# A change to a kernel

A Trainium2 kernel in raw Bass. Each change is traced through the code before it is run; then its result is given, and at the end why.

## The inputs

From the reference program:

~~~python
kernel_name = 'mk_macaron_d2_jaxref_r8_d034b1'
~~~

The reference program's inputs, by name, type and shape:

~~~text
L0_attn_x: float32 [8, 256, 128]
L0_attn_Wqkv: float32 [384, 128]
L0_attn_Wproj: float32 [128, 128]
L0_attn_bproj: float32 [128]
L0_ffn_norm_g: float32 [128]
L0_ffn_norm_b: float32 [128]
L0_ffn_slot_g: float32 [128]
L0_ffn_slot_b: float32 [128]
L0_ffn_scale: float32 [1]
L0_ffn_slot_embeds: float32 [16, 64, 128]
L0_ffn_Wg: float32 [16, 128, 256]
L0_ffn_bg: float32 [16, 256]
L0_ffn_Wu: float32 [16, 128, 256]
L0_ffn_bu: float32 [16, 256]
L0_ffn_Wd: float32 [16, 256, 128]
L0_ffn_bd: float32 [16, 128]
L1_attn_Wq: float32 [128, 128]
L1_attn_Wk: float32 [128, 128]
L1_attn_Wv: float32 [128, 128]
L1_attn_Wo: float32 [128, 128]
L1_attn_bo: float32 [128]
L1_attn_proj: float32 [16, 32, 8]
L1_ffn_w1_w: float32 [512, 128]
L1_ffn_w1_s: float32 [512]
L1_ffn_w2_w: float32 [512, 128]
L1_ffn_w2_s: float32 [512]
L1_ffn_h1_w: float32 [512, 512]
L1_ffn_h1_s: float32 [512]
L1_ffn_h2_w: float32 [512, 512]
L1_ffn_h2_s: float32 [512]
L1_ffn_w3_w: float32 [128, 512]
L1_ffn_w3_s: float32 [128]
~~~

## The kernel

This version passes the check below. Parts that the changes do not touch are left out, as marked.

~~~python
from contextlib import ExitStack
import concourse.bass as bass
import concourse.mybir as mybir
import numpy as np
ALU = mybir.AluOpType
ACT = mybir.ActivationFunctionType
F32 = mybir.dt.float32
F32R = mybir.dt.float32r
AX_X = mybir.AxisListType.X
P = 128
BATCHES, SEQ, D = 8, 256, 128
TILES = BATCHES * SEQ // P
PER = SEQ // P
EXPERTS, SLOTS, FE = 16, 64, 256
NSLOT = EXPERTS * SLOTS
ST = NSLOT // P
OW = D + 2
HEADS, HD = 16, 8
FEAT = 32
HF = HEADS * FEAT
FG = HF // P
VA = P // FEAT * HD + P // FEAT
HID = 512
HK = HID // P
CHUNK = 512
CHUNKS = BATCHES * SEQ // CHUNK
LN_EPS = 1e-5
ATT_EPS = 1e-6
QK_SCALE = HD ** -0.5
# ... lines 30 to 37 stand in the diff
    steps=BATCHES * 4, mom=BATCHES * 4)
FFN_TOTALS = dict(
    pool=BATCHES * LN_STEPS["a"], turned=BATCHES, zt=BATCHES, p1=CHUNKS * HK, p2=CHUNKS * HK, silu=CHUNKS * HK,
    ha=CHUNKS * HK, pb=CHUNKS * HK, hb=CHUNKS * HK, pc=CHUNKS * HK, hc=CHUNKS * HK, p3=CHUNKS, yt=CHUNKS, yp=CHUNKS,
    added=CHUNKS, mom=BATCHES * 4)
TOTALS = {"m0": MOE_TOTALS, "m1": MOE_TOTALS, "f0": FFN_TOTALS, "f1": FFN_TOTALS}
def as32(ap):
    return ap.bitcast(F32)
def build(nc, ins, out, stages=("m0", "la", "m1", "f0", "fa", "f1")):
    before = dict(zip(stages, ("init",) + tuple(stages[:-1])))
    with ExitStack() as ctx:
        def sb(name, shape, dtype=F32, scope=ctx):
            return scope.enter_context(nc.sbuf_tensor(name, shape, dtype))
        sems = {}
        def sem(name):
            stage, _, what = name.partition("_")
            if stage in TOTALS and what != "x":
                name = f"{stage[0]}_{what}"
            if name not in sems:
                sems[name] = ctx.enter_context(nc.semaphore(name))
            return sems[name]
# ... lines 59 to 62 left out
        def plain(eng, value):
            if isinstance(value, int):
                return value
            count = eng.to_reg(value)
            eng.wait_ge(sem("pool_const" if eng is nc.gpsimd else "dve_const"), 1)
            return count
        def reached(name, value, eng=None):
            value = value + earlier(name)
            return sem(name), value if eng is None else plain(eng, value)
        def due(value):
            return not isinstance(value, int) or value > 0
        class Steps:
            def __init__(self, name, base=0):
                self.sem, self.n = sem(name), base + earlier(name)
            def step(self):
                self.n = self.n + 1
                return 1
# ... lines 80 to 86 stand in the diff
        fresh = sb("fresh", [P, PER, 2])
        bn6 = sb("bn6", [P, 4, 6])
        rstd = sb("rstd", [P, 2, 8])
        z_in = sb("z_in", [P, 2, PER, D])
        bproj_bc = sb("bproj_bc", [P, D])
        bo_bc = sb("bo_bc", [P, D])
        headmask = sb("headmask", [P, D])
        featmask = sb("featmask", [P, VA])
        wqkv = sb("wqkv", [P, 3 * D])
        wproj = sb("wproj", [P, D])
        fw = sb("fw", [P, 4, D])
        proj_bd = sb("proj_bd", [P, HF])
        ffn_s = sb("ffn_s", [P, 4, HK])
        w3_s = sb("w3_s", [P, 2])
# ... lines 101 to 124 stand in the diff
        affine = sb("affine", [P, 2, D], F32, moe2)
        cols = sb("cols", [P, 6], F32, moe2)
        zcol = sb("zcol", [P, 2, PER], F32, moe2)
        se_stat = sb("se_stat", [P, ST, 8], F32, moe2)
        se_r = sb("se_r", [P, 2, ST], F32, moe2)
        moe3 = ExitStack()
        comb = sb("comb", [P, BATCHES, ST, SEQ], F32, moe3)
        moe3.close()
        la = ExitStack()
        la_zt = sb("la_zt", [P, 2, SEQ], F32, la)
        la_min = sb("la_min", [P, 2, 2 * SEQ], F32, la)
        la_qk = sb("la_qk", [P, 2, 2 * SEQ], F32, la)
        la_v = sb("la_v", [P, 2, PER, D + 1], F32, la)
        la_kv = sb("la_kv", [P, 2, 2, D], F32, la)
        la_o = sb("la_o", [P, 2, 2, SEQ], F32, la)
        la.close()
        moe2.close()
        moe.close()
        l1 = ExitStack()
        ffw = sb("ffw", [P, 2 * HID + 2 * HK * HID + HK * D], F32, l1)
        w1, w2 = ffw[:, 0:HID], ffw[:, HID:2 * HID]
# ... lines 146 to 152 stand in the diff
        act_b = sb("act_b", [P, HK, CHUNKS * CHUNK], F32, ffn)
        silu_out = sb("silu_out", [P, 2, CHUNK], F32, ffn)
        y_t = sb("y_t", [P, 2, CHUNK], F32, ffn)
        ffn.close()
        fa = ExitStack()
        fa_zt = sb("fa_zt", [P, 2, SEQ], F32, fa)
        fa_qkt = sb("fa_qkt", [P, 2, 2, SEQ], F32, fa)
        fa_sq = sb("fa_sq", [P, 2, 2 * SEQ], F32, fa)
        fa_c = sb("fa_c", [P, 2, 3, 4 * HEADS], F32, fa)
        fa_phi = sb("fa_phi", [P, 2, 4, HF], F32, fa)
        fa_phit = sb("fa_phit", [P, 2, PER, FG, P], F32, fa)
        fa_vaug = sb("fa_vaug", [P, 2, PER, FG, VA], F32, fa)
        fa_kv = sb("fa_kv", [P, 2, FG, VA], F32, fa)
        fa_den = sb("fa_den", [P, 2, PER * HEADS], F32, fa)
        fa_o = sb("fa_o", [P, 2, PER, D], F32, fa)
        fa_ot = sb("fa_ot", [P, 2, SEQ], F32, fa)
        fa_y = sb("fa_y", [P, 2, PER, D], F32, fa)
        fa.close()
        l1.close()
        ps = ctx.enter_context(nc.psum_tensor("ps", [P, 8, 512], F32))
        block = ctx.enter_context(nc.Block())
        def batch(b):
            return bass.ds(b * PER, PER) if not isinstance(b, int) else slice(b * PER, b * PER + PER)
        def looped(eng, step, first, last):
            pairs = (last - first) // 2
# ... lines 178 to 184 left out
        def store_slots(copy, j, p, k):
            for h in range(2):
                col = (h ^ p) * 512 + h * SLOTS
                dst = expert_io[:, 1 + 4 * k:5 + 4 * k, :]
                dst = dst[:, :, j * P + col:j * P + col + SLOTS] if isinstance(j, int) else dst[:, :, bass.ds(j * P + col, SLOTS)]
                last = copy(dst, ps[:, 6 + k, :].rearrange("p (t h s) -> p t h s", t=4, h=2)[:, :, h, :])
            return last
        @block.sync
        def _(sp):
            sp.dma_start(ident[:], ins["ident"]).then_inc(sem("ld_const"), 16)
# ... lines 195 to 203 left out
            for dst, name in ((wqkv, "wqkv"), (wproj, "wproj"), (headmask, "headmask"), (featmask, "featmask"),
                              (proj_bd, "proj_bd"), (w3_s[:, 0:1], "w3_s")):
                sp.dma_start(dst[:] if dst is not w3_s else dst, ins[name]).then_inc(sem("ld_w"), 16)
# ... lines 207 to 210 left out
            for st in stages:
# ... lines 212 to 223 left out
                if st == "f0":
                    if "m1" in stages:
                        sp.wait_ge(*reached("m1_slots", BATCHES))
                    sp.dma_start(ffw[:], ins["ffw"]).then_inc(sem("ld_ffw"), 16)
            last = stages[-1]
            view = out.rearrange("(t p) d -> p t d", p=P)
            for c in range(CHUNKS):
                sp.wait_ge(sem(f"{last}_x"), 2 * c + 2)
# ... lines 232 to 234 left out
        def _(pool):
# ... lines 236 to 238 left out
            def slot_norm():
                pool.wait_ge(sem("se_moments"), ST)
                go = Steps("se_pool")
                pool.tensor_scalar(se_r[:, 0, :], se_stat[:, :, 7], LN_EPS, None, ALU.add).then_inc(go.sem, go.step())
                pool.wait_ge(go.sem, plain(pool, go.n))
                pool.tensor_tensor(se_r[:, 1, :], se_r[:, 0, :], half_power[:, 0:ST], ALU.pow).then_inc(go.sem, go.step())
                pool.wait_ge(go.sem, plain(pool, go.n))
                for t in range(ST):
                    row = logits[:, 1, 0, t * D:t * D + D]
                    pool.tensor_scalar(row, row, se_stat[:, t, 6:7], se_r[:, 1, t:t + 1],
                                       ALU.subtract, ALU.mult).then_inc(sem("se_norm"), 1)
            def norm(st, b, p):
# ... lines 251 to 253 left out
                go = Steps(f"{st}_pool", b * LN_STEPS[key])
# ... lines 255 to 257 left out
                pool.wait_ge(go.sem, plain(pool, go.n))
                pool.tensor_tensor(r[:, 2:4], r[:, 0:2], half_power[:, 0:2], ALU.pow).then_inc(go.sem, go.step())
                pool.wait_ge(go.sem, plain(pool, go.n))
                scale = r[:, 2:4]
                if moe_ln:
                    pool.tensor_tensor(r[:, 4:6], scale, scale, ALU.mult).then_inc(go.sem, go.step())
                    pool.wait_ge(go.sem, plain(pool, go.n))
                    pool.tensor_tensor(r[:, 0:2], r[:, 4:6], var, ALU.mult).then_inc(go.sem, go.step())
                    pool.wait_ge(go.sem, plain(pool, go.n))
                    pool.tensor_scalar(r[:, 4:6], r[:, 0:2], LN_EPS, None, ALU.add).then_inc(go.sem, go.step())
                    pool.wait_ge(go.sem, plain(pool, go.n))
                    pool.tensor_tensor(r[:, 0:2], r[:, 4:6], half_power[:, 0:2], ALU.pow).then_inc(go.sem, go.step())
                    pool.wait_ge(go.sem, plain(pool, go.n))
                    pool.tensor_tensor(r[:, 6:8], r[:, 0:2], scale, ALU.mult).then_inc(go.sem, go.step())
                    pool.wait_ge(go.sem, plain(pool, go.n))
                    scale = r[:, 6:8]
                if due(b - 1):
                    pool.wait_ge(*reached(f"{st}_turned", b - 1, pool))
                if isinstance(b, int) and b == 0 and before[st] != "init":
                    pool.wait_ge(*reached(f"{before[st]}_turned", BATCHES, pool))
                pool.tensor_tensor(z_in[:, p], x[:, batch(b), :],
                                          moments[:, batch(b), 0:1].broadcast_to([P, PER, D]), ALU.subtract).then_inc(go.sem, go.step())
                pool.wait_ge(go.sem, plain(pool, go.n))
                pool.tensor_tensor(z_in[:, p], z_in[:, p], scale.unsqueeze(2).broadcast_to([P, PER, D]), ALU.mult).then_inc(go.sem, go.step())
                if moe_ln:
                    pool.wait_ge(go.sem, plain(pool, go.n))
                    pool.tensor_tensor(z_in[:, p], z_in[:, p],
                                              affine[:, 0:1, :].broadcast_to([P, PER, D]), ALU.mult).then_inc(go.sem, go.step())
                    pool.wait_ge(go.sem, plain(pool, go.n))
                    pool.tensor_tensor(z_in[:, p], z_in[:, p],
                                              affine[:, 1:2, :].broadcast_to([P, PER, D]), ALU.add).then_inc(go.sem, go.step())
            def moe_pool(st):
                def keep(b, p):
                    if due(b - 1):
# ... lines 292 to 332 stand in the diff
                looped(pool, step, 1, BATCHES - 3)
                step(BATCHES - 3, 2, 1)
                step(BATCHES - 2, 3, 0, False)
            for st in stages:
                if st == "m0":
                    slot_norm()
                if st[0] == "m":
                    pool.wait_ge(sem("ld_affine"), 16)
                    moe_pool(st)
                else:
                    all_batches(pool, lambda b, j, p: norm(st, b, p))
        @block.tensor
        def _(pe):
            def turn(dst, src):
                return pe.transpose(dst, src, ident[:])
            def three(dst, a_hi, a_lo, b_hi, b_lo, start, stop):
                pe.matmul(dst, a_hi, b_lo, start=start, stop=False, skip_group_check=True)
                pe.matmul(dst, a_lo, b_hi, start=False, stop=False, skip_group_check=True)
                return pe.matmul(dst, a_hi, b_hi, start=False, stop=stop, skip_group_check=True)
# ... lines 352 to 357 left out
            def moe_tensor(st):
                ROW0, ROW1 = 4, 6
                def tokens(b, p):
                    if due((b - 1) * 2):
                        pe.wait_ge(*reached(f"{st}_sub", (b - 1) * 2))
                    turn_batch(st, b, p, ROW0)
                def rows(b, p):
                    pe.wait_ge(*reached(f"{st}_zthi", b + 1))
                    pe.wait_ge(*reached(f"{st}_ztlo", b + 1))
                    for i in range(PER):
                        if i == 1:
                            if due(b - 1):
                                pe.wait_ge(*reached(f"{st}_slots_a", b - 1))
                            if due(b - 1):
                                pe.wait_ge(*reached(f"{st}_slots_b", b - 1))
                        for h in range(2):
                            cut = slice(h * 512, h * 512 + 512)
                            mm = three(ps[:, (ROW0, ROW1)[i] + h, :], zt_hi[:, p, i * P:i * P + P], zt_lo[:, p, i * P:i * P + P],
                                       se_hi[:, p, cut], se_lo[:, p, cut], True, True)
                        mm.then_inc(sem(f"{st}_rows"), 1)
                def columns(b, p, ks):
                    for k in ks:
                        if due((b - 1) * 4 + (k + 1)):
                            pe.wait_ge(*reached(f"{st}_comb", (b - 1) * 4 + (k + 1)))
                        for h in range(2):
                            t = 2 * k + h
                            cut = slice(t * P, t * P + P)
                            mm = three(ps[:, k, h * SEQ:h * SEQ + SEQ], se_hi[:, p, cut], se_lo[:, p, cut],
# ... lines 386 to 404 stand in the diff
                    pe.wait_ge(*reached(f"{st}_disp", b * 2 + 2))
                    pe.wait_ge(*reached(f"{st}_kept", b + 1))
                    for h in range(2):
                        for i in range(PER):
                            mm = pe.matmul(ps[:, ROW1 + h, :], z_slots[:, p, i, :], logits[:, p, i, h * 512:h * 512 + 512],
                                           start=i == 0, stop=i == PER - 1)
                    mm.then_inc(sem(f"{st}_slots"), 1)
                tokens(0, 0)
                rows(0, 0)
                columns(0, 0, range(4))
                pe.wait_ge(*reached(f"{st}_copied", 1))
                shift(0, 0)
                tokens(1, 1)
                def step(b, j, p, ahead=True, last=False):
                    if not last:
                        rows(b + 1, 1 - p)
                        columns(b + 1, 1 - p, (0, 1))
                        pe.wait_ge(*reached(f"{st}_copied", b * 2 + 3))
# ... lines 423 to 433 stand in the diff
                step(BATCHES - 2, 3, 0, False)
                step(BATCHES - 1, 3, 1, False, True)
                def up(e, t, p):
                    pe.wait_ge(*reached(f"{st}_wgu{p}", (t + 1) * 16))
                    for f in range(2):
                        for which in range(2):
                            if due((e - 1) * 2 + (f + 1)):
                                pe.wait_ge(*reached(f"{st}_gelu" if which == 0 else f"{st}_h", (e - 1) * 2 + (f + 1)))
                            w0 = which * FE + f * P
                            mm = pe.matmul(ps[:, 2 * which + f, :], wx[:, p, w0:w0 + P],
                                           expert_io[:, t + 1, p * 512:p * 512 + 512] if isinstance(t, int) else
                                           expert_io[:, bass.ds(t + 1, 1), p * 512:p * 512 + 512].rearrange("p a n -> p (a n)"),
                                           start=True, stop=True)
                            mm.then_inc(sem(f"{st}_gate" if which == 0 else f"{st}_up"), 1)
                def down(e, t, p):
                    pe.wait_ge(*reached(f"{st}_wd{p}", (t + 1) * 16))
                    pe.wait_ge(*reached(f"{st}_h", e * 2 + 2))
                    if due((e - 1) * 2):
# ... lines 452 to 472 left out
                def combine(b, j, p):
                    pe.wait_ge(*reached(f"{st}_staged_a", b + 1))
                    pe.wait_ge(*reached(f"{st}_staged_b", b + 1))
                    if due(b - 1):
# ... lines 477 to 489 left out
            def linear_attention_tensor(st):
                def first(b, p):
                    B = 4 * p
                    if due(b - 1):
# ... lines 494 to 523 left out
                def step(b, j, p):
                    if not (isinstance(b, int) and b == BATCHES - 1):
                        first(b + 1, 1 - p)
                    second(b, p)
                first(0, 0)
                all_batches(pe, step)
            def ffn_tensor(st):
                def tokens(b, p):
                    if due(b - 1):
                        pe.wait_ge(*reached(f"{st}_zt", b - 1))
                    turn_batch(st, b, p, 4 + p)
                def chunk_of(t, c, k=None):
                    cut = slice(c * CHUNK, c * CHUNK + CHUNK) if isinstance(c, int) else bass.ds(c * CHUNK, CHUNK)
                    return t[:, cut] if k is None else t[:, k, cut]
                def gated(c):
                    pe.wait_ge(*reached(f"{st}_zt", c * 2 + 2))
                    flat = zt_all[:].rearrange("p b n -> p (b n)")
                    for o in range(HK):
                        r = o % 2
                        if due(c * 4 + (o - 1)):
# ... lines 544 to 546 left out
                        if due(c * 4 + (o - 1)):
# ... lines 548 to 550 left out
                def hidden(c, q, w, src, done, made):
                    for o in range(HK):
                        if due(c * 4 + (o + 1 - 8)):
# ... lines 554 to 558 left out
                def last_product(c, q):
                    if due(c - 1):
# ... lines 561 to 564 left out
                def turn_back(c, q):
                    pe.wait_ge(*reached(f"{st}_yt", c + 1))
                    if due((c - 1) * 2):
# ... lines 568 to 571 left out
                pe.wait_ge(sem("ld_ffw"), 16)
# ... lines 573 to 601 left out
            def favor_tensor(st):
                def first(b, p):
                    if due((b - 1) * 2):
# ... lines 605 to 619 left out
                    for k in range(2):
                        for i in range(PER):
                            if due((b - 1) * 4 + (2 * k + i + 1)):
# ... lines 623 to 652 left out
                def step(b, j, p):
                    second(b, p)
                    if not (isinstance(b, int) and b == BATCHES - 1):
                        pe.wait_ge(*reached(f"{st}_x", b + 1))
                        first(b + 1, 1 - p)
                first(0, 0)
                all_batches(pe, step)
            pe.wait_ge(sem("ld_const"), 16)
            if "m0" in stages:
# ... lines 662 to 665 left out
                pe.wait_ge(sem("dve_const"), 1)
# ... lines 667 to 673 left out
        def _(act):
            def moe_scalar(st):
                def tokens(b, p):
                    act.wait_ge(*reached(f"{st}_turned", b + 1))
                    act.copy(zt_hi[:, p, :], ps[:, 4, 0:SEQ]).then_inc(sem(f"{st}_zthi"), 1)
                def copies(b, p):
                    if due(b - 1):
# ... lines 681 to 685 left out
                def sums(b, p, ks):
                    for k in ks:
                        act.wait_ge(*reached(f"{st}_maxs", b * 4 + (k + 1)))
                        if due(b * 4 + (k - 1)):
                            act.wait_ge(*reached(f"{st}_zs", b * 4 + (k - 1)))
                        for h in range(2):
                            t = 2 * k + h
                            last = act.activation(junk[:, 2 * (k % 2) + h, :], ps[:, k, h * SEQ:h * SEQ + SEQ], ACT.Exp,
                                                  bias=negmax_s[:, p, t:t + 1], accum_out=zsum_s[:, p, t:t + 1])
                        last.then_inc(sem(f"{st}_zs"), 1)
                def logs(b, p):
                    act.wait_ge(*reached(f"{st}_zs", b * 4 + 4))
                    act.activation(lnz_s[:, p, :], zsum_s[:, p, :], ACT.Ln).then_inc(sem(f"{st}_lnz"), 1)
# ... lines 699 to 702 left out
                def weights(b, p):
                    for k in range(4):
                        act.wait_ge(*reached(f"{st}_shifted", b * 4 + (k + 1)))
                        dst = comb[:, b, 2 * k:2 * k + 2, :] if isinstance(b, int) else comb[:, bass.ds(b, 1), 2 * k:2 * k + 2, :].rearrange("p a t n -> p (a t) n")
                        act.activation(dst, ps[:, k, :].rearrange("p (t n) -> p t n", t=2), ACT.Exp).then_inc(sem(f"{st}_comb"), 1)
                def slots_out(b, j, p):
                    act.wait_ge(*reached(f"{st}_slots", b + 1))
                    store_slots(act.copy, j, p, 0).then_inc(sem(f"{st}_slots_a"), 1)
                act.preload_act_table_set("natural_log_exp_and_others")
                tokens(0, 0)
                copies(0, 0)
                sums(0, 0, range(4))
                logs(0, 0)
                weights(0, 0)
                tokens(1, 1)
                def step(b, j, p, ahead=True, last=False):
                    if not last:
                        copies(b + 1, 1 - p)
                        sums(b + 1, 1 - p, (0, 1))
                    dispatch(b, p)
# ... lines 723 to 732 stand in the diff
                step(BATCHES - 2, 3, 0, False)
                step(BATCHES - 1, 3, 1, False, True)
                def gelus(e, p):
                    for f in range(2):
                        act.wait_ge(*reached(f"{st}_gate", e * 2 + (f + 1)))
                        if due((e - 1) * 2 + (f + 1)):
                            act.wait_ge(*reached(f"{st}_h", (e - 1) * 2 + (f + 1)))
                        bias = bgu[:, 0, e, f:f + 1] if isinstance(e, int) else bgu[:, 0, bass.ds(e, 1), f]
                        act.activation(gate[:, f, :], ps[:, f, :], ACT.Gelu, bias=bias).then_inc(sem(f"{st}_gelu"), 1)
                gelus(0, 0)
                with act.Fori(0, ST - 1) as t:
                    gelus(t * 2 + 1, 1)
                    gelus(t * 2 + 2, 0)
                gelus(EXPERTS - 1, 1)
                def stage(b, j, p):
                    if due((b - 1) * 2):
                        act.wait_ge(*reached(f"{st}_combined", (b - 1) * 2))
# ... lines 750 to 763 left out
            def ffn_scalar(st):
                def chunk_of(t, c, o):
                    return t[:, o, c * CHUNK:c * CHUNK + CHUNK] if isinstance(c, int) else t[:, o, bass.ds(c * CHUNK, CHUNK)]
                def tokens(b, p):
                    act.wait_ge(*reached(f"{st}_turned", b + 1))
                    dst = zt_all[:, b, :] if isinstance(b, int) else zt_all[:, bass.ds(b, 1), :].rearrange("p a n -> p (a n)")
                    act.copy(dst, ps[:, 4 + p, 0:SEQ]).then_inc(sem(f"{st}_zt"), 1)
                def silus(c):
                    for o in range(HK):
                        r = o % 2
                        act.wait_ge(*reached(f"{st}_p1", c * 4 + (o + 1)))
                        if due(c * 4 + (o - 1)):
# ... lines 776 to 778 left out
                def gelus(c, q, dst, which, made, done):
                    for o in range(HK):
                        act.wait_ge(*reached(f"{st}_{made}", c * 4 + (o + 1)))
                        act.activation(chunk_of(dst, c, o), ps[:, 4 * q + o, :], ACT.Gelu, scale=ffn_s[:, which, o:o + 1])\
# ... lines 783 to 791 left out
                for dst, which, made, done in ((act_b, 2, "pb", "hb"), (act_a, 3, "pc", "hc")):
                    with act.Fori(0, CHUNKS // 2) as c:
                        gelus(c * 2, 0, dst, which, made, done)
                        gelus(c * 2 + 1, 1, dst, which, made, done)
                for c in range(CHUNKS):
                    act.wait_ge(*reached(f"{st}_p3", c + 1))
                    if due(c - 1):
# ... lines 799 to 820 left out
                def step(b, j, p):
                    second(b, p)
                    if not (isinstance(b, int) and b == BATCHES - 1):
                        first(b + 1, 1 - p)
# ... lines 825 to 833 left out
        @block.vector
        def _(dve):
            def after(st, b):
                go = Steps(f"{st}_mom", b * 4)
                if due(b):
                    dve.wait_ge(*reached(f"{st}_x", b, dve))
                for i in range(PER):
                    src = x[:, b * PER + i, :] if isinstance(b, int) else x[:, bass.ds(b * PER + i, 1), :].rearrange("p a d -> p (a d)")
                    dve.bn_stats(bn6[:, i, :], src).then_inc(go.sem, go.step())
                dve.wait_ge(go.sem, plain(dve, go.n))
                for i in range(PER):
                    dve.bn_aggr(fresh[:, i, :], bn6[:, i, :]).then_inc(go.sem, go.step())
                dve.wait_ge(go.sem, plain(dve, go.n))
                dve.tensor_copy(moments[:, batch(b), :], fresh[:]).then_inc(sem(f"{st}_x"), 1)
            def moe_vector(st):
                def tokens(b, p):
                    dve.wait_ge(*reached(f"{st}_zthi", b + 1))
# ... lines 851 to 856 stand in the diff
                            .then_inc(sem(f"{st}_maxn"), 1)
                def max_s(b, p, ks):
                    for k in ks:
                        dve.wait_ge(*reached(f"{st}_columns", b * 4 + (k + 1)))
                        dve.tensor_reduce(negmax_s[:, p, 2 * k:2 * k + 2], ps[:, k, :].rearrange("p (t n) -> p t n", t=2),
                                          AX_X, ALU.max, negate=True).then_inc(sem(f"{st}_maxs"), 1)
                def subtract(b, p):
                    dve.wait_ge(*reached(f"{st}_spread", b + 1))
                    for i in range(PER):
                        dve.tensor_tensor(logits[:, p, i, :], logits[:, p, i, :],
                                          ps[:, 4:6, :].rearrange("p h n -> p (h n)"), ALU.add).then_inc(sem(f"{st}_sub"), 1)
                def slots_out(b, j, p):
                    dve.wait_ge(*reached(f"{st}_slots", b + 1))
                    store_slots(dve.tensor_copy, j, p, 1).then_inc(sem(f"{st}_slots_b"), 1)
                tokens(0, 0)
                max_n(0, 0)
                max_s(0, 0, range(4))
# ... lines 874 to 884 stand in the diff
                step(0, 0, 0)
                looped(dve, step, 1, BATCHES - 3)
                step(BATCHES - 3, 2, 1)
                step(BATCHES - 2, 3, 0, False)
                step(BATCHES - 1, 3, 1, False, True)
                def mix(e, p):
                    for f in range(2):
                        dve.wait_ge(*reached(f"{st}_gelu", e * 2 + (f + 1)))
                        dve.wait_ge(*reached(f"{st}_up", e * 2 + (f + 1)))
                        if due(e - 1):
                            dve.wait_ge(*reached(f"{st}_down", e - 1))
                        bias = bgu[:, 1, e, f:f + 1] if isinstance(e, int) else bgu[:, 1, bass.ds(e, 1), f]
                        dve.scalar_tensor_tensor(hmid[:, p, f, :], ps[:, 2 + f, :], bias, gate[:, f, :], ALU.add, ALU.mult)\
                            .then_inc(sem(f"{st}_h"), 1)
                def outputs(e, t, p):
                    dve.wait_ge(*reached(f"{st}_down", e + 1))
                    for half in range(2):
                        rows = slice(half * 64, half * 64 + 64)
                        block_t = expert_io[rows, t, :] if isinstance(t, int) else expert_io[rows, bass.ds(t, 1), :].rearrange("p a n -> p (a n)")
                        dst = block_t.rearrange("p (j q o) -> p q j o", q=2, o=OW)[:, half ^ p, :, 0:D]
                        bias = bd_bc[rows, e:e + 1, :] if isinstance(e, int) else bd_bc[rows, bass.ds(e, 1), :]
                        dve.tensor_tensor(dst, ps[rows, 4 + p, :].rearrange("p (j o) -> p j o", o=D),
                                          bias.broadcast_to([64, BATCHES // 2, D]), ALU.add).then_inc(sem(f"{st}_eo"), 1)
# ... lines 908 to 922 left out
                def stage(b, j, p):
                    if due((b - 1) * 2):
# ... lines 925 to 927 left out
                def residual(b, j, p):
                    go = Steps(f"{st}_steps", b * 4)
# ... lines 930 to 933 left out
                    for i in range(PER):
                        tile = b * PER + i
                        xt = x[:, tile, :] if isinstance(b, int) else x[:, bass.ds(tile, 1), :].rearrange("p a d -> p (a d)")
                        dve.scalar_tensor_tensor(xt, ps[:, 2 * p + i, 0:D], zcol[:, p, i:i + 1], xt, ALU.mult, ALU.add).then_inc(go.sem, go.step())
                    dve.wait_ge(go.sem, plain(dve, go.n))
# ... lines 939 to 945 left out
            def linear_attention_vector(st):
# ... lines 947 to 953 left out
                def second(b, p):
                    B = 4 * p
                    dve.wait_ge(*reached(f"{st}_kvp", b + 1))
                    dve.tensor_tensor(la_kv[:, p, 0, :], ps[:, B + 1, SEQ:SEQ + D], headmask[:], ALU.mult).then_inc(sem(f"{st}_kv"), 1)
                    dve.tensor_scalar(la_kv[:, p, 1, :], headmask[:], ps[:, B + 1, SEQ + D:SEQ + D + 1], None, ALU.mult)\
                        .then_inc(sem(f"{st}_kv"), 1)
                    go = Steps(f"{st}_steps", b * 5)
# ... lines 961 to 966 left out
                    dve.tensor_tensor(la_o[:, p, 0, :], ps[:, B + 3, 0:SEQ], den, ALU.mult).then_inc(go.sem, go.step())
                    dve.wait_ge(*reached(f"{st}_yp", b + 1))
                    tmp = la_min[:, p, 0:SEQ].rearrange("p (i d) -> p i d", i=PER)
                    dve.tensor_tensor(tmp, ps[:, B + 2, SEQ:2 * SEQ].rearrange("p (i d) -> p i d", i=PER),
                                             bproj_bc[:].unsqueeze(1).broadcast_to([P, PER, D]), ALU.add).then_inc(go.sem, go.step())
# ... lines 972 to 974 left out
                    dve.wait_ge(go.sem, plain(dve, go.n))
                    after(st, b)
                def step(b, j, p):
                    if not (isinstance(b, int) and b == BATCHES - 1):
                        first(b + 1, 1 - p)
                    second(b, p)
# ... lines 981 to 983 left out
            def ffn_vector(st):
                def gated(c):
                    for o in range(HK):
# ... lines 987 to 989 left out
                        dst = act_a[:, o, c * CHUNK:c * CHUNK + CHUNK] if isinstance(c, int) else act_a[:, o, bass.ds(c * CHUNK, CHUNK)]
                        dve.scalar_tensor_tensor(dst, ps[:, 2 * r + 1, :], ffn_s[:, 1, o:o + 1], silu_out[:, r, :], ALU.mult, ALU.mult)\
# ... lines 992 to 1002 left out
            def favor_vector(st):
                def first(b, p):
                    cc = fa_c[:, p]
                    go = Steps(f"{st}_steps", b * 11)
# ... lines 1007 to 1015 left out
                    for a in range(4):
                        dve.tensor_tensor(fa_phi[:, p, a, :].rearrange("p (h m) -> p h m", m=FEAT),
                                          ps[:, 4 + a, :].rearrange("p (h m) -> p h m", m=FEAT),
                                          cc[:, 2, a * HEADS:a * HEADS + HEADS].unsqueeze(2).broadcast_to([P, HEADS, FEAT]),
                                          ALU.subtract).then_inc(sem(f"{st}_sub"), 1)
# ... lines 1021 to 1024 left out
                def second(b, p):
                    go = Steps(f"{st}_steps", b * 11 + 6)
                    dve.wait_ge(*reached(f"{st}_kvp", b + 1))
                    dve.tensor_tensor(fa_kv[:, p], ps[:, 3, SEQ:SEQ + FG * VA].rearrange("p (g v) -> p g v", g=FG),
                                      featmask[:].unsqueeze(1).broadcast_to([P, FG, VA]), ALU.mult).then_inc(sem(f"{st}_kv"), 1)
# ... lines 1030 to 1036 left out
                    for i in range(PER):
                        last = dve.tensor_tensor(fa_o[:, p, i, :].rearrange("p (g h d) -> p g h d", g=FG, h=4),
                                                 num[:, i, :, 0:VA - 4].rearrange("p g (h d) -> p g h d", h=4),
                                                 den[:, i].unsqueeze(3).broadcast_to([P, FG, 4, HD]), ALU.mult)
                        if i == 0:
                            last.then_inc(go.sem, go.step())
                    last.then_inc(sem(f"{st}_o"), 1)
                    dve.wait_ge(*reached(f"{st}_yp", b + 1))
                    dve.tensor_tensor(fa_y[:, p], ps[:, 1, 0:SEQ].rearrange("p (i d) -> p i d", i=PER),
                                             bo_bc[:].unsqueeze(1).broadcast_to([P, PER, D]), ALU.add).then_inc(go.sem, go.step())
                    dve.wait_ge(go.sem, go.n)
                    xb = x[:, batch(b), :]
                    dve.tensor_tensor(xb, xb, fa_y[:, p], ALU.add).then_inc(go.sem, go.step())
                    dve.wait_ge(go.sem, plain(dve, go.n))
                    after(st, b)
                def step(b, j, p):
                    second(b, p)
                    if not (isinstance(b, int) and b == BATCHES - 1):
                        first(b + 1, 1 - p)
                dve.memset(fa_vaug[:, :, :, :, VA - 4:VA], 1.0).then_inc(sem(f"{st}_vones"), 1)
# ... lines 1057 to 1065 stand in the diff
                    dve.wait_ge(sem(f"ld_x{b // 4}"), 16)
                after("init", b)
            if "m0" in stages:
                dve.wait_ge(sem("ld_se"), 32)
                go = Steps("se_steps")
                for k in range(2):
                    dve.tensor_tensor(cols[:, 3 + k:4 + k], cols[:, k:k + 1], cols[:, 2:3], ALU.mult).then_inc(go.sem, go.step())
                for t in range(ST):
                    dve.bn_stats(se_stat[:, t, 0:6], logits[:, 1, 0, t * D:t * D + D]).then_inc(go.sem, go.step())
                dve.wait_ge(go.sem, go.n)
                for t in range(ST):
                    dve.bn_aggr(se_stat[:, t, 6:8], se_stat[:, t, 0:6]).then_inc(sem("se_moments"), 1)
                flat = logits[:, 0, 0, :]
                for k in range(2):
                    dve.wait_ge(sem("se_turned"), 4 * k + 4)
                    dve.tensor_scalar(flat[:, k * 512:k * 512 + 512], ps[:, k, :], cols[:, 3:4], cols[:, 4:5], ALU.mult, ALU.add).then_inc(go.sem, go.step())
                dve.wait_ge(go.sem, go.n)
                pairs = flat.rearrange("p (t h s) -> p t h s", t=ST, h=2)
                go2 = Steps("se_ready")
# ... lines 1085 to 1089 left out
                dve.tensor_tensor(se_lo[:, 0, :], flat, as32(se_hi[:, 0, :]), ALU.subtract).then_inc(go2.sem, go2.step())
                for h in range(2):
                    dve.tensor_tensor(swapped[1][:, :, 1 - h, :], pairs[:, :, h, :],
                                              as32(swapped[0][:, :, 1 - h, :]), ALU.subtract).then_inc(go2.sem, go2.step())
                dve.memset(junk[:, 0, 0:1], 0.0).then_inc(sem("se_ready"), 1)
                go2.n += 1
                dve.wait_ge(go2.sem, go2.n)
            for st in stages:
# ... lines 1098 to 1101 left out
                if st == "f0":
                    dve.tensor_scalar(w3_s[:, 1:2], w3_s[:, 0:1], 0.5, None, ALU.mult).then_inc(sem("w3_half"), 1)
                {"m": moe_vector, "l": linear_attention_vector, "f": ffn_vector}[st[0]](st) if st != "fa" else favor_vector(st)
def arrange(a):
# ... lines 1106 to 1108 left out
    got = {
        "x": np.ascontiguousarray(a["L0_attn_x"].reshape(BATCHES * SEQ, D)),
        "ident": np.eye(P, dtype=f),
        "slot_embeds": np.ascontiguousarray(a["L0_ffn_slot_embeds"].reshape(NSLOT, D)),
        "cols": np.ascontiguousarray(np.stack([a["L0_ffn_slot_g"], a["L0_ffn_slot_b"], np.broadcast_to(a["L0_ffn_scale"], (D,))], 1)),
# ... lines 1114 to 1126 left out
        "ffw": np.concatenate([t(a["L1_ffn_w1_w"]), t(a["L1_ffn_w2_w"]), rows(t(a["L1_ffn_h1_w"]), HK),
# ... lines 1128 to 1139 left out
def kernel(**inputs):
# ... lines 1141 to 1144 left out
    ins = {k[3:]: nc.dram_tensor(k, v.shape, F32, kind="ExternalInput").ap() for k, v in arrays.items()}
# ... lines 1146 to 1149 left out
~~~

## The check

Each version is built for the chip and then run in the instruction-level simulator with its race detector on. The run must end, and the outputs must be finite and agree with the reference within bounds. A version can fail by a data race, a semaphore race, a deadlock, NaN or inf, wrong values, a read of memory that it has not written, or a refusal by the build. The simulator fills memory that was never written with NaN and refuses most reads of bytes that still belong to an earlier tile.

## Change 1, to the kernel above

~~~diff
--- before.py
+++ after.py
@@ -30,8 +30,8 @@
 LN_STEPS = {"m": 11, "a": 4}
 MOE_TOTALS = dict(
     pool=BATCHES * LN_STEPS["m"], turned=BATCHES, kept=BATCHES, zthi=BATCHES, ztlo=BATCHES, rows=BATCHES * PER,
-    copied=BATCHES * PER, maxn=BATCHES * PER, diagn=BATCHES * PER, columns=BATCHES * 4, maxs=BATCHES * 4,
-    zs=BATCHES * 4, lnz=BATCHES, pools=BATCHES * 3, diags=BATCHES * 2, spread=BATCHES, sub=BATCHES * PER,
+    copied=BATCHES * PER, maxn=BATCHES * PER, columns=BATCHES * 4, maxs=BATCHES * 4,
+    zs=BATCHES * 4, lnz=BATCHES, shift=BATCHES * 3, spread=BATCHES, sub=BATCHES * PER,
     disp=BATCHES * PER, shifted=BATCHES * 4, comb=BATCHES * 4, slots=BATCHES, slots_a=BATCHES, slots_b=BATCHES,
     wgu0=EXPERTS // 2 * 16, wgu1=EXPERTS // 2 * 16, wd0=EXPERTS // 2 * 16, wd1=EXPERTS // 2 * 16, gate=EXPERTS * 2, up=EXPERTS * 2, gelu=EXPERTS * 2, h=EXPERTS * 2,
     down=EXPERTS, eo=EXPERTS * 2, sums=ST, staged_a=BATCHES, staged_b=BATCHES, combined=BATCHES * PER,
@@ -80,7 +80,7 @@
         x = sb("x", [P, TILES, D])
         moments = sb("moments", [P, TILES, 2])
         ident = sb("ident", [P, P])
-        ones_r = sb("ones_r", [P, P], F32R)
+        ident_r = sb("ident_r", [P, P], F32R)
         half_power = sb("half_power", [P, 16])
         eps2 = sb("eps2", [P, PER])
         two = sb("two", [P, 2 * BATCHES])
@@ -101,24 +101,22 @@
         moe = ExitStack()
         se_hi = sb("se_hi", [P, 2, NSLOT], F32R, moe)
         se_lo = sb("se_lo", [P, 2, NSLOT], F32R, moe)
-        diag_s = sb("diag_s", [P, 2, NSLOT], F32R, moe)
+        zt_hi = sb("zt_hi", [P, 2, SEQ], F32R, moe)
+        zt_lo = sb("zt_lo", [P, 2, SEQ], F32R, moe)
+        junk = sb("junk", [P, 4, SEQ], F32, moe)
         moe2 = ExitStack()
         expert_io = sb("expert_io", [P, ST + 1, BATCHES * OW], F32, moe2)
         bd_bc = sb("bd_bc", [P, EXPERTS, D], F32, moe2)
         wx = sb("wx", [P, 2, 3 * FE], F32, moe2)
         bgu = sb("bgu", [P, 2, EXPERTS, 2], F32, moe2)
         logits = sb("logits", [P, 2, PER, NSLOT], F32, moe2)
-        zt_hi = sb("zt_hi", [P, 2, SEQ], F32R, moe2)
-        zt_lo = sb("zt_lo", [P, 2, SEQ], F32R, moe2)
-        diag_n = sb("diag_n", [P, 2, PER, P], F32R, moe2)
-        junk = sb("junk", [P, 4, SEQ], F32, moe2)
-        negmax_n = sb("negmax_n", [P, 2, PER], F32, moe2)
+        negmax_n = sb("negmax_n", [P, 2, PER], F32R, moe2)
         negmax_s = sb("negmax_s", [P, 2, ST], F32, moe2)
         zsum_s = sb("zsum_s", [P, 2, ST], F32, moe2)
         lnz_s = sb("lnz_s", [P, 2, ST], F32, moe2)
-        shift_s = sb("shift_s", [P, ST], F32, moe2)
-        shift_hi = sb("shift_hi", [P, ST], F32R, moe2)
-        shift_lo = sb("shift_lo", [P, ST], F32, moe2)
+        shift_s = sb("shift_s", [P, 2, ST], F32, moe2)
+        shift_hi = sb("shift_hi", [P, 2, ST], F32R, moe2)
+        shift_lo = sb("shift_lo", [P, 2, ST], F32R, moe2)
         z_slots = sb("z_slots", [P, 2, PER, D], F32, moe2)
         gate = sb("gate", [P, 2, CHUNK], F32, moe2)
         hmid = sb("hmid", [P, 2, 2, CHUNK], F32, moe2)
@@ -146,7 +144,7 @@
         h1 = ffw[:, 2 * HID:(2 + HK) * HID].rearrange("p (k o) -> p k o", k=HK)
         h2 = ffw[:, (2 + HK) * HID:(2 + 2 * HK) * HID].rearrange("p (k o) -> p k o", k=HK)
         w3 = ffw[:, (2 + 2 * HK) * HID:].rearrange("p (k o) -> p k o", k=HK)
-        pad = sb("pad", [P, 6 * NSLOT - ffw.shape[1]], F32, l1)
+        pad = sb("pad", [P, 4 * NSLOT + 8 * SEQ - ffw.shape[1]], F32, l1)
         ffn = ExitStack()
         zt_all = sb("zt_all", [P, BATCHES, SEQ], F32, ffn)
         act_a = sb("act_a", [P, HK, CHUNKS * CHUNK], F32, ffn)
@@ -292,41 +290,26 @@
                         pool.wait_ge(*reached(f"{st}_slots", b - 1, pool))
                     pool.wait_ge(*reached(f"{st}_pool", b * LN_STEPS["m"] + LN_STEPS["m"], pool))
                     pool.tensor_copy(z_slots[:, p], z_in[:, p]).then_inc(sem(f"{st}_kept"), 1)
-                def diagonals_n(b, p):
-                    pool.wait_ge(*reached(f"{st}_maxn", b * 2 + 2, pool))
-                    if due((b - 1) * 4):
-                        pool.wait_ge(*reached(f"{st}_shifted", (b - 1) * 4, pool))
-                    for i in range(PER):
-                        last = pool.tensor_scalar(diag_n[:, p, i, :], ident[:], negmax_n[:, p, i:i + 1], None, ALU.mult)
-                        last.then_inc(sem(f"{st}_diagn"), 1)
-                def diagonals_s(b, p):
+                def slot_shifts(b, p):
+                    if due(b - 1):
+                        pool.wait_ge(*reached(f"{st}_spread", b - 1, pool))
                     pool.wait_ge(*reached(f"{st}_lnz", b + 1, pool))
-                    go = Steps(f"{st}_pools", b * 3)
-                    pool.tensor_tensor(shift_s[:], negmax_s[:, p, :], lnz_s[:, p, :], ALU.subtract).then_inc(go.sem, go.step())
+                    go = Steps(f"{st}_shift", b * 3)
+                    pool.tensor_tensor(shift_s[:, p], negmax_s[:, p, :], lnz_s[:, p, :], ALU.subtract).then_inc(go.sem, go.step())
                     pool.wait_ge(go.sem, plain(pool, go.n))
-                    pool.tensor_copy(shift_hi[:], shift_s[:]).then_inc(go.sem, go.step())
+                    pool.tensor_copy(shift_hi[:, p], shift_s[:, p]).then_inc(go.sem, go.step())
                     pool.wait_ge(go.sem, plain(pool, go.n))
-                    pool.tensor_tensor(shift_lo[:], shift_s[:], as32(shift_hi[:]), ALU.subtract).then_inc(go.sem, go.step())
-                    pool.wait_ge(go.sem, plain(pool, go.n))
-                    if due(b):
-                        pool.wait_ge(*reached(f"{st}_spread", b, pool))
-                    for k, part in enumerate((as32(shift_hi[:]), shift_lo[:])):
-                        pool.tensor_tensor(diag_s[:, k, :].rearrange("p (t s) -> p t s", t=ST),
-                                           ident[:].unsqueeze(1).broadcast_to([P, ST, P]),
-                                           part.unsqueeze(2).broadcast_to([P, ST, P]),
-                                           ALU.mult).then_inc(sem(f"{st}_diags"), 1)
+                    pool.tensor_tensor(shift_lo[:, p], shift_s[:, p], as32(shift_hi[:, p]), ALU.subtract).then_inc(go.sem, go.step())
                 norm(st, 0, 0)
                 keep(0, 0)
                 norm(st, 1, 1)
                 keep(1, 1)
-                diagonals_n(0, 0)
-                diagonals_s(0, 0)
+                slot_shifts(0, 0)
                 def step(b, j, p, ahead=True):
                     if ahead:
                         norm(st, b + 2, p)
                     if ahead or isinstance(b, int) and b < BATCHES - 1:
-                        diagonals_n(b + 1, 1 - p)
-                        diagonals_s(b + 1, 1 - p)
+                        slot_shifts(b + 1, 1 - p)
                     if ahead:
                         keep(b + 2, p)
                 step(0, 0, 0)
@@ -386,19 +369,20 @@
                                        zt_hi[:, p, :], zt_lo[:, p, :], h == 0, False)
                         mm.then_inc(sem(f"{st}_columns"), 1)
                 def spread(b, p):
-                    pe.wait_ge(*reached(f"{st}_diags", b * 2 + 2))
-                    for h in range(2):
-                        cut = slice(h * 512, h * 512 + 512)
-                        pe.matmul(ps[:, ROW0 + h, :], ones_r[:], diag_s[:, 1, cut], start=True, stop=False)
-                        mm = pe.matmul(ps[:, ROW0 + h, :], ones_r[:], diag_s[:, 0, cut], start=False, stop=True)
+                    pe.wait_ge(*reached(f"{st}_shift", b * 3 + 3))
+                    for t in range(ST):
+                        dst = ps[:, ROW0 + t // 4, t % 4 * P:t % 4 * P + P]
+                        pe.matmul(dst, shift_lo[:, p, t:t + 1].broadcast_to([P, P]), ident_r[:], start=True, stop=False)
+                        mm = pe.matmul(dst, shift_hi[:, p, t:t + 1].broadcast_to([P, P]), ident_r[:], start=False, stop=True)
                     mm.then_inc(sem(f"{st}_spread"), 1)
                 def shift(b, p):
-                    pe.wait_ge(*reached(f"{st}_diagn", b * 2 + 2))
+                    pe.wait_ge(*reached(f"{st}_maxn", b * 2 + 2))
                     for k in range(4):
                         pe.wait_ge(*reached(f"{st}_zs", b * 4 + (k + 1)))
                         for i in range(PER):
                             mm = pe.matmul(ps[:, k, :].rearrange("p (h i n) -> p i h n", h=2, i=PER)[:, i],
-                                           ones_r[:], diag_n[:, p, i:i + 1, :].broadcast_to([P, 2, P]),
+                                           negmax_n[:, p, i:i + 1].broadcast_to([P, P]),
+                                           ident_r[:].unsqueeze(1).broadcast_to([P, 2, P]),
                                            start=False, stop=i == PER - 1, skip_group_check=True)
                         mm.then_inc(sem(f"{st}_shifted"), 1)
                 def slots(b, p):
@@ -423,11 +407,12 @@
                     spread(b, p)
                     if not last:
                         columns(b + 1, 1 - p, (2, 3))
-                        shift(b + 1, 1 - p)
                         pe.wait_ge(*reached(f"{st}_copied", b * 2 + 4))
                     slots(b, p)
                     if ahead:
                         tokens(b + 2, p)
+                    if not last:
+                        shift(b + 1, 1 - p)
                 step(0, 0, 0)
                 looped(pe, step, 1, BATCHES - 3)
                 step(BATCHES - 3, 2, 1)
@@ -723,10 +708,11 @@
                     if not last:
                         sums(b + 1, 1 - p, (2, 3))
                         logs(b + 1, 1 - p)
-                        weights(b + 1, 1 - p)
                     slots_out(b, j, p)
                     if ahead:
                         tokens(b + 2, p)
+                    if not last:
+                        weights(b + 1, 1 - p)
                 step(0, 0, 0)
                 looped(act, step, 1, BATCHES - 3)
                 step(BATCHES - 3, 2, 1)
@@ -851,6 +837,8 @@
                     dve.tensor_tensor(zt_lo[:, p, :], ps[:, 4, 0:SEQ], as32(zt_hi[:, p, :]), ALU.subtract)\
                         .then_inc(sem(f"{st}_ztlo"), 1)
                 def max_n(b, p):
+                    if due((b - 1) * 4):
+                        dve.wait_ge(*reached(f"{st}_shifted", (b - 1) * 4))
                     for i in range(PER):
                         dve.wait_ge(*reached(f"{st}_copied", b * 2 + (i + 1)))
                         dve.tensor_reduce(negmax_n[:, p, i:i + 1], logits[:, p, i, :], AX_X, ALU.max, negate=True)\
@@ -874,11 +862,11 @@
                 tokens(1, 1)
                 def step(b, j, p, ahead=True, last=False):
                     if not last:
-                        max_n(b + 1, 1 - p)
                         max_s(b + 1, 1 - p, (0, 1))
                     subtract(b, p)
                     if not last:
                         max_s(b + 1, 1 - p, (2, 3))
+                        max_n(b + 1, 1 - p)
                     slots_out(b, j, p)
                     if ahead:
                         tokens(b + 2, p)
@@ -1057,9 +1045,8 @@
                 first(0, 0)
                 all_batches(dve, step)
             dve.memset(two[:], 2.0).then_inc(sem("dve_two"), 1)
-            dve.memset(junk[:, 0, 0:P], 1.0).then_inc(sem("dve_one"), 1)
-            dve.wait_ge(sem("dve_one"), 1)
-            dve.tensor_copy(ones_r[:], junk[:, 0, 0:P]).then_inc(sem("dve_const"), 1)
+            dve.wait_ge(sem("ld_const"), 16)
+            dve.tensor_copy(ident_r[:], ident[:]).then_inc(sem("dve_const"), 1)
             dve.wait_ge(sem("dve_const"), 1)
             for b in range(BATCHES):
                 if b % 4 == 0:
~~~

### Trace

1. Hunks in order.
- Totals: `diagn`, `pools` and `diags` go; `shift=BATCHES * 3` comes.
- `ones_r` becomes `ident_r`, F32R [128,128].
- Scope `moe`: `diag_s` goes; `zt_hi`, `zt_lo` and `junk` move in from `moe2`. `diag_n` goes, `negmax_n` becomes F32R, and the `shift_*` tensors gain a parity index. `pad` is recomputed.
- Pool: `diagonals_n` and `diagonals_s` become `slot_shifts`.
- PE: `spread` (banks 4, 5) and `shift` (banks 0 to 3) use broadcast stationary columns; `shift` moves to the end of the step.
- ACT: `weights` moves to the end of the step.
- DVE: `max_n` gains a `shifted` wait and moves after `max_s(…, (2, 3))`.
- Constants: `dve_one` goes; `ident_r` is copied after `ld_const`.

2. Layout, in fp32 elements. Old `moe` is 2048 + 2048 + 2048 = 6144. New is 2048 + 2048 + 512 + 512 + 1024 = 6144. `pad` is 4096 + 2048 - 5632 = 512, as before. The base of `moe2` and the start of `zt_all` therefore stay put. `moe2` loses 2560 and gains 24, so space shrinks.

3. New overlap in `moe`: `ffw` covers elements 0 to 5632, so `zt_hi`, `zt_lo` and half of `junk` now lie under its load. The load waits for `m1_slots` at 8. `slots(7)` follows `rows(7)` and `columns(7)` on PE, the last readers of `zt_*`; the Trainium skill's TensorE page says matmuls start and complete in program order. `junk` is last written by `sums(7)`, which feeds `zs`, then `lnz`, `shift`, `spread`, `sub`, `disp` and `slots`. Every printed access is ordered. Omitted tail lines could touch `junk`; nothing printed shows that.

4. New overlap in `moe2`: by offsets, `logits` ends at 17104, `z_slots` at about 17720, `gate` at about 18740, `hmid` at about 20790, and `comb` starts at about 21140. The FFN tensors end at 2048 + 8192 + 8192 + 1024 + 1024 = 20480. `silu_out` (18432 to 19456) now covers the tail of `gate` and part of `hmid`. Its writer waits for f0's `p1`, issued by PE after m1's `down(15)`, which waited for `h` and thus for the `gate` reads. `y_t` over `hmid` comes later still. `comb` stays clear, and `la` keeps its place relative to `comb`.

5. Constants: does `ident_r` exist before use? DVE waits `ld_const` at 16, the same value PE uses, copies, and raises `dve_const`; PE waits `dve_const` at 1 before m0. Ones and zeros are exact in F32R. The 1.0 fill of `junk` had only `ones_r` as its printed reader.

6. Arithmetic of `shift`: stationary `negmax_n[:, p, i]` broadcast to [128,128], moving identity repeated twice. out[m,n] is the sum over k of negmax[k]·I[k,n], that is negmax[n], for both h blocks of 128 columns. The old product of ones and a diagonal gave the same. The old code also rounded this value into F32R `diag_n`. The shift is common to all slots of a token, so the rounding only scales that token's weights.

7. Arithmetic of `spread`: for t = 0, bank 4 columns 0 to 127; t = 3, columns 384 to 511; t = 7, bank 5 columns 384 to 511. Does start=True for t = 1 spoil t = 0? The PSUM page of the Trainium skill says `first_mm` clears bits over the bank, not data. Both products of t = 0 have been issued by then, so nothing more is added there. Low plus high matches the old sum, with low again rounded to F32R.

8. Accumulation bits for the delayed `shift`: `columns` sets bits in bank k, h = 0 with start and h = 1 without. Between it and `shift` PE now writes banks 6, 7 and 4 only. Bits in banks 0 to 3 survive, so start=False adds.

9. `slot_shifts` hazards: for b = 0 and 1 no wait is due. For b = 2 it waits `spread` at 1, the last reader of parity 0. For b = 7 it waits 6, covering batch 5. RAW inside Pool: two waits on `go.n` separate the three operations. PE waits b*3+3, that is 3 for b = 0 and 24 for b = 7, matching the total 24. `negmax_s[p]` is rewritten by `max_s(b+2)`, behind `columns(b+2)`, `comb(b+1)` and PE's `shift(b+1)`, which follows `spread(b)` and so Pool's reads. `lnz_s` is held by the same chain.

10. `negmax_n` reuse: `max_n(2)` waits `shifted` at 4, meaning `shift(0)` is complete. `max_n(7)` waits 24, covering batches 0 to 5. RAW into PE: `maxn` at 2 for b = 0 and 16 for b = 7. With `diagonals_n` gone, its waits on `maxn` and `shifted` reappear in `shift` and `max_n`.

11. `max_n` after `subtract(b)`: could it read altered logits? `subtract(b)` alters parity p and `max_n(b+1)` reads 1-p. `subtract(b+1)` comes in the next DVE step. The next copy into those logits lies beyond `slots(b+1)`; the exact wait in `copies` is omitted, its `due(b - 1)` head is printed and unchanged.

12. Deadlock trial, b = 1. PE: `rows(2)`, `columns(2, 0..1)` need `comb(1)`, supplied by ACT at the end of step 0 after PE's `shift(1)`. `spread(1)` needs `slot_shifts(1)`, which needs `logs(1)` of ACT step 0. `subtract(1)` follows, then `disp(1)`, `columns(2, 2..3)`, `slots(1)`, `tokens(3)` (Pool `norm(3)` precedes `slot_shifts(2)`), then `shift(2)`. The last needs `maxn` at 6; DVE does `max_n(2)` before `slots_out(1)`, needing `shifted` 4 and `copied` 6, both available. ACT `weights(2)` comes after `tokens(3)`, and `slots_out(1)` needs only `slots(1)`. Step 6 does `shift(7)` and `weights(7)`; step 7 does none. At entry, `shift(0)` needs `maxn` 2 and `zs`, both independent of Pool. No cycle.

13. PSUM banks: `shift(b+1)` in bank k waits `zs`, so the DVE and ACT reads of that bank have ended; `weights` waits `shifted` per bank. Meanwhile slot stores read banks 6 and 7, and `tokens` uses bank 4 after `sub`. Disjoint.

14. Operand legality: F32R operands on both matmul sides, unit partition step, step 0 in the free dimension. 4-byte starts satisfy element alignment. `tensor_reduce` max writing F32R is a new builder exposure; a max accumulates no sum, yet the Trainium skill does not say how a builder treats it, nor whether a step-0 F32R stationary is refused.

15. Weighing: no printed line gives a race, cycle or numeric fault. The riskiest new access is `max_n` overwriting `negmax_n` while PE reads it as weights, closed by `dve.wait_ge(*reached(f"{st}_shifted", (b - 1) * 4))`. The remaining doubt is a builder refusal of the F32R reduce or the broadcast weights. A pass is expected.

Verdict before the run: it passes the check (chance of passing: 80 in 100).

### Result

The version passed the check.

## Why change 1 passed

A near version failed with a data race:

~~~text
RaceCondition: Single-core race (core 0)
READ(expert_io) without proper synchronization with prior op WRITE(ffw) that updates ld_ffw to 16, but this READ only waited on ld_ffw >= 0. The prior op is SDMA packets on HWDGE queue of SP (qSPDynamicHW) engines 0,1,2,3,4,5,6,7,8,9,10,11,12,13,14,15 (#82 on engine 0).
Prior Instruction I-173 :  SP DMACopy wait:S[m_slots]>=16 out=[dt.float32@ffw_set:[[5632, 128], [1, 5632]]] in=[dt.float32@in_ffw_set:[[5632, 128], [1, 5632]]] queue=qSPDynamicHW mode=Copy oob_is_err=True cce_op=AluOpType.bypass single_packet=False ant_dge_precooked=True  update:S[ld_ffw]+=16
[cut]
~~~

From that version to this one:

~~~diff
--- before.py
+++ after.py
@@ -102,4 +102,7 @@
         se_hi = sb("se_hi", [P, 2, NSLOT], F32R, moe)
         se_lo = sb("se_lo", [P, 2, NSLOT], F32R, moe)
+        zt_hi = sb("zt_hi", [P, 2, SEQ], F32R, moe)
+        zt_lo = sb("zt_lo", [P, 2, SEQ], F32R, moe)
+        junk = sb("junk", [P, 4, SEQ], F32, moe)
         moe2 = ExitStack()
         expert_io = sb("expert_io", [P, ST + 1, BATCHES * OW], F32, moe2)
@@ -108,7 +111,4 @@
         bgu = sb("bgu", [P, 2, EXPERTS, 2], F32, moe2)
         logits = sb("logits", [P, 2, PER, NSLOT], F32, moe2)
-        zt_hi = sb("zt_hi", [P, 2, SEQ], F32R, moe2)
-        zt_lo = sb("zt_lo", [P, 2, SEQ], F32R, moe2)
-        junk = sb("junk", [P, 4, SEQ], F32, moe2)
         negmax_n = sb("negmax_n", [P, 2, PER], F32R, moe2)
         negmax_s = sb("negmax_s", [P, 2, ST], F32, moe2)
@@ -145,5 +145,5 @@
         h2 = ffw[:, (2 + HK) * HID:(2 + 2 * HK) * HID].rearrange("p (k o) -> p k o", k=HK)
         w3 = ffw[:, (2 + 2 * HK) * HID:].rearrange("p (k o) -> p k o", k=HK)
-        pad = sb("pad", [P, 6 * NSLOT - ffw.shape[1]], F32, l1)
+        pad = sb("pad", [P, 4 * NSLOT + 8 * SEQ - ffw.shape[1]], F32, l1)
         ffn = ExitStack()
         zt_all = sb("zt_all", [P, BATCHES, SEQ], F32, ffn)
~~~

The riskiest place is the region that `ffw` reuses. `sp.dma_start(ffw[:], ins["ffw"])` waits for `reached("m1_slots", BATCHES)`, the `S[m_slots]>=16` of the message. At that point m1's expert phase may still be using `expert_io`. No semaphore guards it, so the layout must.

In the earlier kernel, `se_hi`, `se_lo` and `diag_s` made `moe` 6144 elements long, so the 5632 of `ffw` ended before `expert_io`. Change 1 removes `diag_s` (2048). It puts `zt_hi` (512), `zt_lo` (512) and `junk` (1024) into `moe`, making 6144 again. Their printed uses are finished before `slots(7)` completes.

In the near version these three stayed in `moe2`. `moe` was 4096 long, and `ffw` reached 1536 elements into `expert_io`. The message names that pair: a READ of `expert_io` after the DMA's WRITE of `ffw`, having waited only on `ld_ffw >= 0`. It does not name the reader. The `pad` line gives 512 in both versions and does not matter.

The deciding rule comes from the code's own layout and wait, and the message confirms it: a load released by `m1_slots` may cover only buffers dead by then.

On a chip. No chip run of this version is shown, and a pass in the simulator leaves that open.

The trace in hindsight. The forecast was right. Steps 2 and 3 decided it, with `moe` at 6144, `ffw` ending at 5632 and the moved buffers dead at `m1_slots`. They never name `expert_io` as what lies beyond, and step 15 ranks `negmax_n` as riskiest instead.

Step 8 is false: "PE now writes banks 6, 7 and 4 only". For k = 0 and 1, `spread` also writes banks 4 and 5 in between, so bank 5 is missing, and so are the banks of the later `columns` products, such as 2 and 3; still, none of banks 0 to 3 is written between its own `columns` and its `shift`. Step 12 is false: "both independent of Pool". Pool's `norm(st, 0, 0)` writes the `z_in` on which they depend; no cycle follows.

Steps 3 and 11 rested partly on omitted lines. The pass settles step 14's doubts: the build takes the F32R max reduce and the step-0 stationary.

To carry over. When a buffer is removed from a scope whose space a later early-released load reuses, add up what remains against the load's size, and check that every buffer under the load is dead at the semaphore value that releases it.
